# A change to a kernel

A Trainium2 kernel in raw Bass. Each change is traced through the code before it is run; then its result is given, and at the end why.

## The inputs

From the reference program:

~~~python
kernel_name = 'mk_seq_postln_d2_jaxref_r8_462d90'
~~~

The reference program's inputs, by name, type and shape:

~~~text
L0_attn_x: float32 [4, 1024, 128]
L0_attn_gamma: float32 [128]
L0_attn_w_q: float32 [128, 1024]
L0_attn_w_kv: float32 [128, 2048]
L0_attn_null_kv: float32 [16, 4, 64]
L0_attn_q_scale: float32 [64]
L0_attn_k_scale: float32 [64]
L0_attn_w_out: float32 [1024, 128]
L0_ffn_router_w: float32 [8, 128]
L0_ffn_gate_w: float32 [8, 352, 128]
L0_ffn_up_w: float32 [8, 352, 128]
L0_ffn_down_w: float32 [8, 128, 352]
L1_attn_q_weight: float32 [128, 16, 8]
L1_attn_v_weight: float32 [128, 16, 8]
L1_attn_out_w: float32 [128, 128]
L1_attn_out_b: float32 [128]
L1_ffn_gate_w: float32 [128, 16]
L1_ffn_gate_b: float32 [16]
L1_ffn_shared_wg: float32 [128, 64]
L1_ffn_shared_wu: float32 [128, 64]
L1_ffn_shared_wd: float32 [64, 128]
L1_ffn_experts_wg: float32 [16, 128, 64]
L1_ffn_experts_wu: float32 [16, 128, 64]
L1_ffn_experts_wd: float32 [16, 64, 128]
~~~

## The kernel

This version passes the check below. Parts that the changes do not touch are left out, as marked.

~~~python
from contextlib import ExitStack
import numpy as np
import concourse.bass as bass
from concourse import mybir
F32 = mybir.dt.float32
BF16 = mybir.dt.bfloat16
I32 = mybir.dt.int32
U32 = mybir.dt.uint32
ALU = mybir.AluOpType
ACT = mybir.ActivationFunctionType
AX = mybir.AxisListType
P = 128
NB, SEQ, D = 4, 1024, 128
TT = SEQ // P
H, DH = 16, 64
NNULL = 2
HG = 4
NG = H // HG
TURNS = NB * NG
KW = HG * DH
NKEY = SEQ + NNULL
# ... lines 22 to 29 left out
EPS = 1e-5
CREDIT = 1
# ... lines 32 to 34 left out
CH = NB * P
# ... lines 36 to 42 left out
TAB = HG * NKT + TT * HG
# ... lines 44 to 46 left out
def constants():
    sl = slopes()
    p = np.arange(P)[:, None, None]
    jt = np.arange(TT)
# ... lines 51 to 63 left out
    selr = np.zeros((4, 2, 3, 4, 2, DH), np.float32)
# ... lines 65 to 74 left out
    blk = np.zeros((P, P), np.float32)
    for h in range(H1):
        blk[h * DH1:(h + 1) * DH1, h * DH1:(h + 1) * DH1] = DH1 ** -0.5
    rank = np.concatenate([np.tile(E0 - np.arange(E0), NB), np.tile(E1 - np.arange(E1), NB)])
# ... lines 79 to 87 left out
def build(nc, a, out):
    ctx = ExitStack()
    with ctx:
        def sb(name, shape, dt=F32, scope=ctx):
            return scope.enter_context(nc.sbuf_tensor(name, shape, dt))
        def ps(name, shape, dt=F32, scope=ctx):
            return scope.enter_context(nc.psum_tensor(name, shape, dt))
        X = sb("X", [P, TT, NB, D])
        idf = sb("idf", [P, P])
        idb = sb("idb", [P, P], BF16)
        rank = sb("rank", [P, NB * (E0 + E1)])
        half = sb("half", [P, 2, 64])
        rw0 = sb("rw0", [P, E0])
        w1q = sb("w1q", [P, 2, D])
        ow1 = sb("ow1", [P, D])
        xn = sb("xn", [P, NB, D])
        zero = sb("zero", [P, D])
        st_zy = ctx.enter_context(nc.semaphore("st_zy"))
        st_z, zero_ok = ctx.enter_context(nc.semaphore("st_z")), ctx.enter_context(nc.semaphore("zero_ok"))
# ... lines 107 to 143 stand in the diff
        yg = nc.dram_tensor("yg", (E0 * FULL + GAP, D), F32).ap()
        spent = []
        with ExitStack() as sc:
            def s1(name):
                spent.append(nc.alloc_semaphore(name))
                return spent[-1]
            wt = sb("wts", [P, 2, 3 * KW], F32, sc)
            wo = sb("wo", [P, 2, 2, D], F32, sc)
            tabs = sb("tabs", [P, NG, TAB], F32, sc)
            GK = sb("GK", [P, NKEY], BF16, sc)
            E = sb("E", [P, TT, 2, 2, DH], BF16, sc)
            selr = sb("selr", [6 * HG, 4, P], BF16, sc)
            nvt = sb("nvt", [NNULL, NG, KW], F32, sc)
            nkT = sb("nkT", [P, 2 * NG, NNULL], F32, sc)
            scl = sb("scl", [P, 3], F32, sc)
            sums = sb("sums", [P, 2, 32], F32, sc)
# ... lines 160 to 162 left out
            w1qt = sb("w1qt", [P, D], F32, sc)
            w1v = sb("w1v", [P, D], F32, sc)
            w1m = sb("w1m", [P, D], F32, sc)
            blk = sb("blk", [P, D], F32, sc)
            nks = sb("nks", [H * NNULL, 2, DH], F32, sc)
            nk2 = sb("nk2", [H * NNULL, 2, DH], F32, sc)
            nkss = sb("nkss", [H * NNULL, 2], F32, sc)
            gam = sb("gam", [P, 1], F32, sc)
            xnt = nc.dram_tensor("xnt", (P, NB, TT, P), F32).ap()
            xnst = sb("xnst", [P, 2, NB, P], F32, sc)
            xT = sb("xT", [P, 2, NKEY], F32, sc)
# ... lines 174 to 182 left out
            RT = sb("RT", [6 * HG, SEQ], BF16, sc)
            GQ = sb("GQ", [P, 2, 2, SEQ], BF16, sc)
            QT = sb("QT", [P, 2, 2, SEQ], F32, sc)
            KT = sb("KT", [P, 2, 2, NKEY], F32, sc)
            V = sb("V", [P, 2, NKT, KW], F32, sc)
            Psum = sb("Psum", [P, 2, 2, SEQ], F32, sc)
            Pr = [sb(f"P{i}", [P, 2, NQ[i + 1]], F32, sc) for i in range(4)]
            OT = sb("OT", [P, 2, SEQ], F32, sc)
            rden = sb("rden", [P, 2, 4, 4], F32, sc)
            part = sb("part", [P, 2, 2, 4, D], F32, sc)
# ... lines 193 to 204 stand in the diff
            sq_ok, bd_ok, rn_ok, r_ok, e_ok = s1("sq_ok"), s1("bd_ok"), s1("rn_ok"), s1("r_ok"), s1("e_ok")
            tab_ok, nk_ok = s1("tab_ok"), s1("nk_ok")
            qk, exp_ok, cut, pv, add_ok, ot_ok = s1("qk"), s1("exp_ok"), s1("cut"), s1("pv"), s1("add_ok"), s1("ot_ok")
            summed, x_sum = s1("summed"), s1("x_sum")
# ... lines 209 to 212 left out
            AT = {"P00": "0b", "P01": "0b", "P02": "1b", "P03": "2a", "N0": "3b", "T0": "4b", "V3": "4b", "P10": "5a", "P11": "5b",
# ... lines 214 to 216 left out
            BANK = dict(zip(AT, (0, 1, 1, 0, 0, 0, 1, 1, 0, 1, 0, 1, 0, 1, 0, 1, 1, 0, 0, 1, 0, 1, 1, 0, 1, 0, 0, 1)))
            PREP = tuple(AT)
            PROJ = (("P00", "P01", "P02", "P03"), ("P10", "P11", "P12", "P13"))
            NORMS, TURNED, EDGE, ROOTS = ("N0", "N1"), ("T0", "T1"), ("E0", "E1"), ("R0", "R1")
# ... lines 221 to 225 left out
            def prepared(n, k):
                return len(PREP) * n + PREP.index(k) + 1
            def emptied(n, k):
                same = [j for j in PREP if BANK[j] == BANK[k]]
                return len(same) * n + same.index(k) + 1
            def formed(t, p, j):
# ... lines 232 to 268 stand in the diff
                def clear(t):
                    sp.dma_start(xg.rearrange("(t p r) d -> p t r d", t=TURNS, p=P)[:, bass.ds(t, 1)].rearrange("p t r d -> p (t r) d"),
# ... lines 271 to 294 stand in the diff
                    bank = BANK[k]
                    t = n - 1
                    if not alone and k in PAIR_BEFORE:
                        p, j = PAIR_BEFORE[k]
# ... lines 299 to 301 left out
                    before = [j for j in PREP[:PREP.index(k)] if BANK[j] == bank]
                    if before:
                        pe.wait_ge(prep_ev[bank], emptied(n, before[-1]))
                    elif not isinstance(n, int) or n:
                        pe.wait_ge(prep_ev[bank], emptied(n - 1, SPREAD[1][2 + bank]))
                def project(n, r, lap, c, j, alone):
# ... lines 308 to 316 stand in the diff
                    free_for_prep(n, k, alone)
                    pe.wait_ge(sq_ok, 8 * n + 4 * c + 4)
                    for j in range(4):
                        last = nc.tensor.matmul(W[BANK[k]][32 * j:32 * j + 32, :], sums[:, j % 2, :], sq[:, j, :], start=True, stop=True)
                    last.then_inc(prep_mm, 1)
                def norms_turned(n, c, alone):
                    k = TURNED[c]
                    free_for_prep(n, k, alone)
                    pe.wait_ge(prep_ev[BANK[NORMS[c]]], emptied(n, NORMS[c]))
                    for u in range(4):
                        last = nc.tensor.transpose(W[BANK[k]][:, u * P:(u + 1) * P], rows_n[:, u * P:(u + 1) * P], idf[:])
                    last.then_inc(prep_mm, 1)
                def vals(n, r, j, alone):
                    k = VALS[j]
                    free_for_prep(n, k, alone)
# ... lines 332 to 338 stand in the diff
                    last.then_inc(prep_mm, 1)
                def edges(n, c, alone):
                    k = EDGE[c]
                    free_for_prep(n, k, alone)
                    pe.wait_ge(e_ok, 14 * n + 7 * c + 7)
                    w = W[BANK[k]][:].bitcast(BF16).rearrange("p (a n) -> p a n", a=2)
                    for p in range(2):
                        for u in range(4):
                            last = nc.tensor.transpose(w[:, p, u * P:(u + 1) * P], E[:, 4 * c + u, p].rearrange("p a d -> p (a d)"), idb[:])
                    last.then_inc(prep_mm, 1)
                def roots(n, r, c, alone):
                    k = ROOTS[c]
                    free_for_prep(n, k, alone)
                    pe.wait_ge(r_ok, 10 * n + 5 * c + 5)
                    w = W[BANK[k]][:].bitcast(BF16)
# ... lines 354 to 360 stand in the diff
                    free_for_prep(n, k, alone)
                    if j == 0:
                        pe.wait_ge(prep_ev[BANK[ROOTS[c]]], emptied(n, ROOTS[c]))
                    nc.tensor.matmul(W[BANK[k]][:], selr[:, j, :], RT[:, 512 * c:512 * c + 512], start=True, stop=True).then_inc(prep_mm, 1)
                def prepare(n, r, lap, at, alone=False):
                    for c in range(2):
                        for j in range(4):
                            if AT[PROJ[c][j]] == at:
                                project(n, r, lap, c, j, alone)
# ... lines 370 to 384 left out
                def scores(t, r, p, jt):
# ... lines 386 to 390 left out
                    if jt == 0:
                        for k in SPREAD[1][2 * p:2 * p + 2]:
                            pe.wait_ge(prep_ev[BANK[k]], emptied(t, k))
                    lag = 2 if jt >= 6 else 1
                    for c in range(0, n, 512):
                        w = min(512, n - c)
                        for hh in range(2):
                            d = slice(hh * DH, (hh + 1) * DH)
                            if c == 0:
                                pe.wait_ge(exp_ok, 2 * STEPS * t + 2 * (STEPS + s - lag) + hh + 1)
# ... lines 401 to 409 left out
                def values(t, r, p, jt):
                    s = p * NKT + jt
                    m = min(P, NKEY - jt * P)
                    if s == 0:
                        pe.wait_ge(prep_ev[BANK["R0"]], emptied(t, "R0"))
                        pe.wait_ge(prep_ev[BANK["V2"]], emptied(t, "V2"))
                    if jt == 0:
                        pe.wait_ge(ot_ok, CREDIT + 4 * t + 2 * p)
# ... lines 418 to 427 left out
                def masses(t, p, ahead):
# ... lines 429 to 438 left out
                    last.then_inc(out_mm, 1)
                def masses_turned(t, p, ahead):
# ... lines 441 to 449 left out
                    last.then_inc(out_mm, 1)
                def outputs(t, r, lap, p, half_, ahead):
                    if half_ == 0 and p == 0:
                        pe.wait_ge(ld_wo[r], 16 * (lap + 1))
# ... lines 454 to 459 left out
                    pe.wait_ge(ot_ok, CREDIT + 4 * t + 2 * p + half_ + 1)
                    hold(pe)
                    for u in range(4):
                        at = half_ * 512 + u * P
                        for hh in range(2):
                            d = slice(hh * DH, (hh + 1) * DH)
                            last = nc.tensor.matmul(W[hh][:, u * P:(u + 1) * P], OT[d, p, at:at + P], wo[d, r, p, :], start=True, stop=True)
                            if u == 3:
                                last.then_inc(out_mm, 1)
                def turn(t, r, lap, ahead):
                    past = not isinstance(t, int) or t
                    for s in range(STEPS):
# ... lines 472 to 486 left out
                        elif past:
# ... lines 488 to 492 left out
                        if ahead:
                            prepare(t + 1, 1 - r, lap + r, f"{s}b")
                def finish(t, r):
                    values(t, r, 1, NKT - 1)
                    masses(t, 1, False)
# ... lines 498 to 526 stand in the diff
                    turn(2 * i + 2, 0, i + 1, True)
                turn(TURNS - 1, 1, TURNS // 2 - 1, False)
# ... lines 529 to 535 stand in the diff
                    act.wait_ge(prep_mm, prepared(n, k))
                    if not isinstance(n, int) or n:
                        act.wait_ge(prep_ev[BANK[SPREAD[c][j]]], emptied(n - 1, SPREAD[c][j]))
                    hold(act)
                    nc.scalar.copy(raw[:, c, j, :], W[BANK[k]][:]).then_inc(prep_ev[BANK[k]], 1)
                def square(n, c, j):
                    k = PROJ[c][j]
                    act.wait_ge(prep_ev[BANK[k]], emptied(n, k))
                    if c == 1:
                        act.wait_ge(prep_mm, prepared(n, NORMS[0]))
                    elif not isinstance(n, int) or n:
                        act.wait_ge(prep_mm, prepared(n - 1, NORMS[1]))
                    hold(act)
                    nc.scalar.activation(sq[:, j, :], raw[:, c, j, :], ACT.Square).then_inc(sq_ok, 1)
                def edges_out(n, r, c):
                    k = EDGE[c]
                    act.wait_ge(prep_mm, prepared(n, k))
                    nc.scalar.copy(GQ[:, r, :, 512 * c:512 * c + 512],
                                   W[BANK[k]][:].bitcast(BF16).rearrange("p (a n) -> p a n", a=2)).then_inc(prep_ev[BANK[k]], 1)
# ... lines 555 to 562 left out
                def weights(t, r, p, jt):
# ... lines 564 to 568 left out
                    if jt == 0:
                        act.wait_ge(out_mm, formed(t - 1, p, 0))
# ... lines 571 to 576 left out
                    for hh in range(2):
                        act.wait_ge(qk, 2 * STEPS * t + 2 * s + hh + 1)
                        hold(act)
                        nc.scalar.activation(probs(p, jt)[0:m, hh, 0:n], S[hh][0:m, at:at + n], ACT.Exp,
                                             bias=keyb[0:m, r, (2 * p + hh) * NKT + jt:(2 * p + hh) * NKT + jt + 1]).then_inc(exp_ok, 1)
                def pair_out(t, p):
                    act.wait_ge(pv, STEPS * t + STEPS + (p + 1) * NKT)
                    act.wait_ge(out_mm, formed(t - 1, p, 5))
                    for k in range(2):
                        hold(act)
                        nc.scalar.copy(OT[:, p, k * 512:(k + 1) * 512], O[:, k * 512:(k + 1) * 512]).then_inc(ot_ok, 1)
                def turn(t, r, ahead):
                    for s in range(STEPS):
                        weights(t, r, s // NKT, s % NKT)
                        if s == 0 and (not isinstance(t, int) or t):
                            pair_out(t - 1, 1)
                        if ahead:
# ... lines 594 to 613 stand in the diff
                    turn(2 * i + 2, 0, True)
                turn(TURNS - 1, 1, False)
                pair_out(TURNS - 1, 1)
            @block.vector
            def _(dve):
                credit(dve, *out_ev)
                dve.sem_inc(add_ok, PAST_ADD)
                dve.sem_inc(x_sum, PAST_SUM)
                def rows_out(n, c):
                    k = NORMS[c]
                    dve.wait_ge(prep_mm, prepared(n, k))
                    nc.vector.tensor_copy(rows_n[:], W[BANK[k]][:]).then_inc(prep_ev[BANK[k]], 1)
                def norms_out(n, c):
                    k = TURNED[c]
                    dve.wait_ge(prep_mm, prepared(n, k))
# ... lines 629 to 633 left out
                    nc.vector.tensor_scalar(nm[:, c, :, 0:2 * HG].rearrange("p u (j h) -> p u j h", j=4), w[:, :, :, 0:2], 1e-24, None,
                                            ALU.max).then_inc(prep_ev[BANK[k]], 1)
                def vals_out(n, r, j):
                    k = VALS[j]
                    dve.wait_ge(prep_mm, prepared(n, k))
                    nc.vector.tensor_copy(V[:, r, 2 * j:2 * j + 2, :].rearrange("p a n -> p (a n)"), W[BANK[k]][:]).then_inc(prep_ev[BANK[k]], 1)
                def parts(n, c):
                    dve.wait_ge(rn_ok, 8 * n + 4 * c + 4)
                    if not isinstance(n, int) or n:
                        dve.wait_ge(prep_mm, prepared(n - 1, ROOTS[c]))
# ... lines 644 to 648 left out
                    nc.vector.tensor_tensor(heads(ee[:, 0]), rn[:, c, :, 0:2 * HG].rearrange("p u (j h) -> p u j h", j=4)[:, :, 0:4:2],
                                            heads(rn[:, c, :, 2 * HG:]), ALU.mult).then_inc(e_ok, 1)
# ... lines 651 to 653 left out
                    nc.vector.tensor_tensor(ee[:, 1].rearrange("p u h -> p (u h)"),
                                            tabs[:, bass.ds(n % NG, 1), ga:ga + 4 * HG].rearrange("p a n -> p (a n)"),
                                            ee[:, 0].rearrange("p u h -> p (u h)"), ALU.subtract).then_inc(e_ok, 1)
                    for k in range(2):
                        dve.wait_ge(r_ok, rk + 2 * k + 1)
                        hold(dve)
                        nc.vector.tensor_tensor(rres[:, k], own if k == 0 else rres[:, 0], R[:, at:at + 4, :, k], ALU.subtract).then_inc(r_ok, 1)
                        dve.wait_ge(e_ok, ek + 2 * k + 2)
                        hold(dve)
                        nc.vector.tensor_copy(E[:, at:at + 4, :, :, k], heads(ee[:, k + 1])).then_inc(e_ok, 1)
# ... lines 664 to 668 left out
                        nc.vector.tensor_tensor(heads(ee[:, k + 2]), heads(ee[:, k + 1]), E[:, at:at + 4, :, :, k], ALU.subtract).then_inc(e_ok, 1)
                    dve.wait_ge(e_ok, ek + 6)
                    hold(dve)
                    nc.vector.tensor_copy(E[:, at:at + 4, :, :, 2], heads(ee[:, 3])).then_inc(e_ok, 1)
                def roots_out(n, r, c):
                    k = ROOTS[c]
                    dve.wait_ge(prep_mm, prepared(n, k))
                    if c == 0:
                        nc.vector.tensor_copy(V[0:NNULL, r, NKT - 1, :], W[BANK[k]][0:NNULL, KW:2 * KW])
                    nc.vector.tensor_copy(RT[:, 512 * c:512 * c + 512], W[BANK[k]][0:6 * HG, 0:256].bitcast(BF16)).then_inc(prep_ev[BANK[k]], 1)
                def scale(n, r, c, j):
                    k = SPREAD[c][j]
                    dve.wait_ge(prep_mm, prepared(n, k))
                    dve.wait_ge(prep_ev[BANK[PROJ[c][j]]], emptied(n, PROJ[c][j]))
                    hold(dve)
                    if j % 2 == 0:
                        nc.vector.scalar_tensor_tensor(QT[:, r, j // 2, 512 * c:512 * c + 512], raw[:, c, j, :], scl[:, 2:3], W[BANK[k]][:],
                                                       ALU.mult, ALU.mult).then_inc(prep_ev[BANK[k]], 1)
# ... lines 687 to 709 left out
                def add(t, p, jt):
# ... lines 711 to 719 left out
                    nc.vector.tensor_tensor(x, x, probs(p, jt)[0:m, :, 0:NQ[jt]], ALU.add).then_inc(add_ok, 1)
                def masses_out(t, p):
                    dve.wait_ge(out_mm, formed(t, p, 0))
                    hold(dve)
                    nc.vector.tensor_copy(rows_d[:], W[0][:]).then_inc(out_ev[0], 1)
                def shares_out(t, p):
                    dve.wait_ge(out_mm, formed(t, p, 1))
                    hold(dve)
                    nc.vector.reciprocal(rden[:, p], W[1][:].rearrange("p (u j x) -> p u j x", u=4, j=4)[:, :, :, 0]).then_inc(out_ev[1], 1)
                def outputs_out(t, p, half_):
                    for hh in range(2):
                        dve.wait_ge(out_mm, formed(t, p, 2 + 2 * half_ + hh))
# ... lines 732 to 735 left out
                        nc.vector.tensor_tensor(part[:, half_, hh], W[hh][:].rearrange("p (u d) -> p u d", u=4),
                                                rden[:, p, :, 2 * half_ + hh].unsqueeze(2).broadcast_to([P, 4, D]),
                                                ALU.mult).then_inc(out_ev[hh], 1)
                def gather(t, p, half_):
# ... lines 740 to 743 left out
                    nc.vector.tensor_tensor(part[:, half_, 0], part[:, half_, 0], part[:, half_, 1], ALU.add).then_inc(summed, 1)
# ... lines 745 to 747 left out
                    nc.vector.tensor_tensor(x, x, part[:, half_, 0], ALU.add).then_inc(x_sum, 1)
                def turn(t, r, ahead):
                    past = not isinstance(t, int) or t
                    for s in range(STEPS):
# ... lines 752 to 777 left out
                        if late:
                            add(t, (s - 1) // NKT, (s - 1) % NKT)
                def finish(t):
                    add(t, 1, NKT - 1)
# ... lines 782 to 787 left out
                        gather(t, 1, half_)
                nc.vector.memset(zero[:], 0.0).then_inc(zero_ok, 1)
                nc.vector.memset(half[:, 0, :], -0.5)
# ... lines 791 to 804 stand in the diff
                dve.wait_ge(scale_ok, 1)
                nc.vector.tensor_scalar(sums[:, 0, 2:4], sums[:, 0, 0:2], scl[:, 2:3], scl[:, 2:3], ALU.mult, ALU.mult).then_inc(consts, 1)
                nc.vector.tensor_tensor(nks[:, 1, :], nks[:, 0, :], nks[:, 0, :], ALU.mult).then_inc(null_ss, 1)
                dve.wait_ge(null_ss, 1)
                nc.vector.tensor_reduce(nkss[:, 0:1], nks[:, 1, :], AX.X, ALU.add).then_inc(null_ss, 1)
                dve.wait_ge(null_ss, 2)
                nc.vector.tensor_scalar(nkss[:, 0:1], nkss[:, 0:1], 1e-24, None, ALU.max).then_inc(null_ss, 1)
# ... lines 812 to 817 stand in the diff
                nc.vector.tensor_copy(w1q[:, 1, :], S[1][:, 0:D]).then_inc(m_ok, 1)
# ... lines 819 to 824 stand in the diff
                    turn(2 * i + 2, 0, True)
                turn(TURNS - 1, 1, False)
                finish(TURNS - 1)
            @block.gpsimd
            def _(pool):
                def tables(n, r):
                    pool.wait_ge(exp_ok, 2 * STEPS * n)
                    hold(pool)
                    nc.gpsimd.tensor_copy(keyb[:, r], tabs[:, bass.ds(n % NG, 1), 0:HG * NKT].rearrange("p a n -> p (a n)")).then_inc(tab_ok, 1)
                    nc.gpsimd.tensor_copy(KT[:, r, :, 0:NNULL], nkT[:, bass.ds((n % NG) * 2, 2), :]).then_inc(nk_ok, 1)
                def root(n, c, u):
                    if u == 0:
                        pool.wait_ge(prep_ev[BANK[TURNED[c]]], emptied(n, TURNED[c]))
# ... lines 838 to 841 left out
                    nc.gpsimd.tensor_tensor(rn[:, c, u], nm[:, c, u], powers, ALU.pow).then_inc(rn_ok, 1)
# ... lines 843 to 846 left out
                def cut_future(t, p, jt):
                    s = p * NKT + jt
                    m = min(P, NKEY - jt * P)
                    w = min(P - (NNULL if jt == 0 else 0), NQ[jt])
                    pool.wait_ge(exp_ok, 2 * STEPS * t + 2 * STEPS + 2 * s + 2)
                    hold(pool)
                    own = probs(p, jt)[0:m, :, 0:w]
                    nc.gpsimd.affine_select(own, own, [[0, 2], [1, w]], ALU.is_ge, 0.0, base=NNULL if jt == 0 else 0,
                                            channel_multiplier=-1).then_inc(cut, 1)
                def turn(t, r, ahead):
                    past = not isinstance(t, int) or t
                    if ahead:
                        tables(t + 1, 1 - r)
                    for s in range(STEPS):
                        cut_future(t, s // NKT, s % NKT)
# ... lines 862 to 872 stand in the diff
                nc.gpsimd.tensor_copy(KT[:, 0, :, 0:NNULL], nkT[:, 0:2, :]).then_inc(nk_ok, 1)
                for s in range(STEPS):
                    prepare(0, s)
                turn(0, 0, True)
                for i in range(TURNS // 2 - 1):
                    turn(2 * i + 1, 1, True)
                    turn(2 * i + 2, 0, True)
                turn(TURNS - 1, 1, False)
# ... lines 881 to 896 left out
        def first_of(dve, vals, top, eq, key, mkey, hot, s, n, rk, w):
            shape = [P, NB, w]
            nc.vector.tensor_reduce(top, vals, AX.X, ALU.max).then_inc(s, 1)
# ... lines 900 to 902 left out
            nc.vector.tensor_tensor(key, eq, rk, ALU.mult).then_inc(s, 1)
            dve.wait_ge(s, 5 * n + 3)
            nc.vector.tensor_reduce(mkey, key, AX.X, ALU.max).then_inc(s, 1)
            dve.wait_ge(s, 5 * n + 4)
            nc.vector.tensor_tensor(hot, key, mkey.unsqueeze(2).broadcast_to(shape), ALU.is_equal).then_inc(s, 1)
        with ExitStack() as sc:
# ... lines 909 to 915 stand in the diff
            jays = routes[:, E0 + TT * NB:E0 + TT * NB + NBLK]
            below = routes[:, E0 + TT * NB + NBLK:].rearrange("p (e f) -> p e f", e=E0)
            tri = sb("tri", [P, 2, P], BF16, sc)
            xts = sb("xts0", [P, 2, CH], F32, sc)
# ... lines 920 to 931 left out
            which = sb("which", [P, 3, NBLK], F32, sc)
# ... lines 933 to 962 left out
            def since(engine, sem, n, scale=1):
                if not isinstance(n, int) or n > 0:
                    engine.wait_ge(sem, scale * n)
            @block.sync
            def _(sp):
                for dst, src in ((routes, "c_route"), (tri, "c_tri")):
                    sp.dma_start(dst[:], a[src].bitcast(dst.dtype)).then_inc(ld_r, 16)
# ... lines 970 to 974 left out
                for dst, src in ((gw1, "gw1"), (uw1, "uw1"), (dw1, "dw1"), (sel1, "c_sel1")):
                    sp.dma_start(dst[:], a[src].bitcast(dst.dtype)).then_inc(ld_3, 16)
                sp.wait_ge(cnt, 9)
                sp.wait_ge(put, 16 * TT * NB)
                sp.wait_ge(st_zy, 16 * TURNS)
# ... lines 980 to 999 left out
            def _(pe):
                def turned(c):
                    pe.wait_ge(norms[c % 2].done, nr(c) + 1)
                    if c >= 2:
                        pe.wait_ge(t_ok, c - 1)
                    for b in range(NB):
                        last = nc.tensor.transpose(T[c % 2][:, b * P:(b + 1) * P], X[:, c, b, :], idf[:])
                    last.then_inc(t_mm, 1)
# ... lines 1008 to 1103 left out
            def _(dve):
# ... lines 1105 to 1110 left out
                def place_of(c):
                    dve.wait_ge(rk_mm, c + 1)
                    dve.wait_ge(hold_ok, c + 1)
                    nc.vector.tensor_tensor(spot[:, 0], RK[c % 2][:, 0:NB * E0].rearrange("p (b e) -> p b e", b=NB),
                                            held[:].unsqueeze(1).broadcast_to([P, NB, E0]), ALU.add).then_inc(rk_ok, 1)
                    dve.wait_ge(rk_ok, c + 1)
                    nc.vector.tensor_tensor(spot[:, 1], spot[:, 0], hot0[:, c % 2], ALU.mult).then_inc(spot_ok, 1)
                    nc.vector.tensor_tensor(held[:], held[:], TOT[c % 2][:, 0:E0], ALU.add).then_inc(hold_ok, 1)
                    dve.wait_ge(spot_ok, c + 1)
                    with nc.allow_low_precision("row numbers"):
                        nc.vector.tensor_reduce(place[:, c, :], spot[:, 1], AX.X, ALU.add).then_inc(dst_ok, 1)
# ... lines 1122 to 1135 left out
                nc.vector.tensor_tensor(count[:], held[:], eoff, ALU.subtract).then_inc(cnt, 1)
# ... lines 1137 to 1140 left out
                nc.vector.tensor_reduce(blocks_of[:], over[:], AX.X, ALU.add).then_inc(cnt, 1)
                dve.wait_ge(cnt, 3)
                nc.vector.tensor_tensor(cums[:], blocks_of[:].unsqueeze(1).broadcast_to([P, E0, E0]), below, ALU.mult).then_inc(cnt, 1)
                dve.wait_ge(cnt, 4)
                nc.vector.tensor_reduce(cum[:], cums[:], AX.X, ALU.add).then_inc(cnt, 1)
# ... lines 1146 to 1150 left out
                nc.vector.tensor_reduce(which[:, 0, :], past[:, 0], AX.X, ALU.add).then_inc(cnt, 1)
                dve.wait_ge(cnt, 7)
                nc.vector.tensor_reduce(which[:, 1, :], past[:, 1], AX.X, ALU.add)
                nc.vector.scalar_tensor_tensor(which[:, 2, :], which[:, 0, :], float(FULL // P), jays, ALU.mult, ALU.add).then_inc(cnt, 1)
                dve.wait_ge(cnt, 8)
                nc.vector.tensor_scalar(e_of[:], which[:, 0, :], float(E0 - 1), None, ALU.min)
                nc.vector.tensor_tensor(r_of[:], which[:, 2, :], which[:, 1, :], ALU.subtract).then_inc(cnt, 1)
                for k in range(2):
                    nc.vector.memset(HP[k][KB0[-1][1]:P, (NK0 - 1) * P:NK0 * P], 0.0)
                def step(s, ph, lap):
                    if real(s + 1):
# ... lines 1162 to 1165 left out
                        nc.vector.tensor_tensor(hid[:, k, :], sg[:, k, :], U[k][:, 0:I0], ALU.mult).then_inc(hid_ok, 1)
# ... lines 1167 to 1173 left out
            def _(pool):
                def put_chunk(c):
                    pool.wait_ge(dst_ok, c + 1)
                    for b in range(NB):
                        nc.gpsimd.indirect_dma_start(xg, bass.IndirectOffsetOnAxis(place[:, c, b:b + 1], 0), X[:, c, b, :], None).then_inc(put, 16)
                pool.wait_ge(st_z, 16 * TURNS)
                for c in range(4):
                    norms[c % 2].pool(pool, nr(c))
                for c in range(TT):
                    if c + 4 < TT:
                        norms[c % 2].pool(pool, nr(c + 4))
                    put_chunk(c)
# ... lines 1186 to 1192 stand in the diff
            comb1 = sb("comb1", [3 * NE1, 2, CH], BF16, sc)
            xts = sb("xts", [P, CH], F32, sc)
            sg = sb("sg", [P, 2, CH], F32, sc)
            hid = sb("hid", [P, 2, CH], F32, sc)
            ys = sb("ys", [P, CH], F32, sc)
# ... lines 1198 to 1217 left out
            wt = sb("wt", [P, 3, NB, NE1], F32, sc)
# ... lines 1219 to 1225 left out
            W = ps("W3", [P, 2, CH], F32, sc)
# ... lines 1227 to 1247 left out
            def slots(after, second, second_end):
# ... lines 1249 to 1258 left out
            def _(sp):
                for c in range(TT):
                    sp.wait_ge(norm1.done, n4(c) + 1)
                    sp.dma_start(out[:, c], X[:, c]).then_inc(st_out, 16)
# ... lines 1263 to 1565 left out
def credit(engine, *signals):
    for signal in signals:
        engine.sem_inc(signal, CREDIT)
def hold(engine):
    engine.nop(nofuse=True)
def layout(x):
# ... lines 1572 to 1578 left out
        for k, (at, rows) in enumerate(KB0):
# ... lines 1580 to 1589 left out
    return {
        "x": f(x["L0_attn_x"].reshape(NB, TT, P, D).transpose(2, 1, 0, 3)),
        "gamma": f(x["L0_attn_gamma"].reshape(P, 1)),
        "q_scale": f(np.tile(x["L0_attn_q_scale"], 2).reshape(P, 1)), "k_scale": f(np.tile(x["L0_attn_k_scale"], 2).reshape(P, 1)),
# ... lines 1594 to 1620 left out
~~~

## The check

Each version is built for the chip and then run in the instruction-level simulator with its race detector on. The run must end, and the outputs must be finite and agree with the reference within bounds. A version can fail by a data race, a semaphore race, a deadlock, NaN or inf, wrong values, a read of memory that it has not written, or a refusal by the build. The simulator fills memory that was never written with NaN and refuses most reads of bytes that still belong to an earlier tile.

## Change 1, to the kernel above

~~~diff
--- before.py
+++ after.py
@@ -107,37 +107,41 @@
         def chunk(t, c):
             return t[:, bass.ds(c, 1), :, :].rearrange("p a b d -> p (a b) d")
         class Norm:
-            def __init__(self, name):
+            def __init__(self, name, slots=1):
                 s = lambda n: ctx.enter_context(nc.semaphore(f"{name}_{n}"))
+                self.slots = slots
                 self.stats, self.mean, self.var, self.root, self.done = (
                     s("stats"), s("mean"), s("var"), s("root"), s("done"))
-                self.stat, self.mv = sb(f"{name}_stat", [P, NB, 6]), sb(f"{name}_mv", [P, NB, 2])
-                self.vareps, self.rstd = sb(f"{name}_vareps", [P, NB]), sb(f"{name}_rstd", [P, NB])
+                self.stat, self.mv = sb(f"{name}_stat", [P, slots, NB, 6]), sb(f"{name}_mv", [P, slots, NB, 2])
+                self.vareps, self.rstd = sb(f"{name}_vareps", [P, slots, NB]), sb(f"{name}_rstd", [P, slots, NB])
+            def slot(self, n):
+                return n % self.slots if self.slots > 1 else 0
             def vector_stats(self, dve, src, n):
                 for b in range(NB):
-                    last = nc.vector.bn_stats(self.stat[:, b, :], src[:, b, :])
+                    last = nc.vector.bn_stats(self.stat[:, self.slot(n), b, :], src[:, b, :])
                 last.then_inc(self.stats, 1)
                 dve.wait_ge(self.stats, n + 1)
                 hold(dve)
                 for b in range(NB):
-                    last = nc.vector.bn_aggr(self.mv[:, b, :], self.stat[:, b, :])
+                    last = nc.vector.bn_aggr(self.mv[:, self.slot(n), b, :], self.stat[:, self.slot(n), b, :])
                 last.then_inc(self.mean, 1)
                 dve.wait_ge(self.mean, n + 1)
-                nc.vector.tensor_scalar(self.vareps[:], self.mv[:, :, 1], EPS, None, ALU.add).then_inc(self.var, 1)
+                nc.vector.tensor_scalar(self.vareps[:, self.slot(n)], self.mv[:, self.slot(n), :, 1], EPS, None, ALU.add).then_inc(self.var, 1)
             def vector_apply(self, dve, src, dst, n):
                 dve.wait_ge(self.root, n + 1)
                 for b in range(NB):
-                    last = nc.vector.tensor_scalar(dst[:, b, :], src[:, b, :], self.mv[:, b, 0:1],
-                                                   self.rstd[:, b:b + 1], ALU.subtract, ALU.mult)
+                    last = nc.vector.tensor_scalar(dst[:, b, :], src[:, b, :], self.mv[:, self.slot(n), b, 0:1],
+                                                   self.rstd[:, self.slot(n), b:b + 1], ALU.subtract, ALU.mult)
                 last.then_inc(self.done, 1)
             def vector(self, dve, src, dst, n):
                 self.vector_stats(dve, src, n)
                 self.vector_apply(dve, src, dst, n)
             def pool(self, pool, n):
                 pool.wait_ge(self.var, n + 1)
-                nc.gpsimd.tensor_tensor(self.rstd[:], self.vareps[:], half[:, 0, 0:NB], ALU.pow).then_inc(self.root, 1)
+                nc.gpsimd.tensor_tensor(self.rstd[:, self.slot(n)], self.vareps[:, self.slot(n)], half[:, 0, 0:NB], ALU.pow).then_inc(self.root, 1)
         norm = Norm("norm")
         norm1 = Norm("norm1")
+        first = Norm("first", TT)
         NBLK = 40
         FULL = NB * SEQ
         xg = nc.dram_tensor("xg", (E0 * FULL + GAP, D), F32).ap()
@@ -193,12 +197,12 @@
             S = [ps(f"S{i}", [P, SEQ], F32, sc) for i in range(2)]
             O = ps("O", [P, SEQ], F32, sc)
             W = [ps(f"W{i}", [P, 512], F32, sc) for i in range(2)]
-            ld_x, ld_w, ld_c, ld_f = s1("ld_x"), s1("ld_w"), s1("ld_c"), s1("ld_f")
+            ld_x, ld_w, ld_c, ld_f = [s1(f"ld_x{b}") for b in range(NB)], s1("ld_w"), s1("ld_c"), s1("ld_f")
             ld_xw, ld_wo = [s1(f"ld_xw{i}") for i in range(2)], [s1(f"ld_wo{i}") for i in range(2)]
             consts = s1("consts")
             scale_ok, null_ss, null_rn, null_k, null_t, null_te = (
                 s1("scale_ok"), s1("null_ss"), s1("null_rn"), s1("null_k"), s1("null_t"), s1("null_te"))
-            st_xn, xnt_mm, xnt_ok = s1("st_xn"), s1("xnt_mm"), s1("xnt_ok")
+            st_xn, xnt_mm, xnt_ok, ld_rows = s1("st_xn"), s1("xnt_mm"), s1("xnt_ok"), s1("ld_rows")
             g_mm, g_ok, m_mm, m_ok = s1("g_mm"), s1("g_ok"), s1("m_mm"), s1("m_ok")
             prep_mm, prep_ev = s1("prep_mm"), [s1(f"prep_ev{i}") for i in range(2)]
             out_mm, out_ev = s1("out_mm"), [s1(f"out_ev{i}") for i in range(2)]
@@ -232,37 +236,23 @@
                 return PAST_OUT + 12 * t + 6 * p + j + 1
             def stored(t, p, bank, j):
                 return CREDIT + 6 * t + 3 * p + j
-            first = [norm, norm1]
+            AHEAD = 4
+            AT_LAPS = {6: (2, 3), 9: (4, 5), 13: (6, 7)}
+            DVE_LAPS = {4: (2, 3), 9: (4, 5), 13: (6, 7)}
+            ACT_LAPS = {7: (2, 3), 10: (4, 5), 14: (6, 7)}
+            def half_of(h):
+                return X[:, 4 * (h % 2):4 * (h % 2) + 4, h // 2, :]
             xns0 = [xn[:], Psum[:, 1, 0, 0:CH].rearrange("p (b d) -> p b d", b=NB)]
             def bcast(ap, shape):
                 return ap.broadcast_to(shape)
             block = sc.enter_context(nc.Block())
             @block.sync
             def _(sp):
-                credit(sp, st_xn)
-                sp.dma_start(idf[:], a["c_idf"]).then_inc(ld_f, 16)
-                sp.dma_start(gam[:], a["gamma"]).then_inc(ld_f, 16)
-                for c in range(TT):
-                    sp.dma_start(X[:, c], a["x"][:, c]).then_inc(ld_x, 16)
-                for dst, src in ((idb, "c_idb"), (rank, "c_rank"), (tabs, "c_tab"), (GK, "c_gk"), (E, "c_edge"), (selr, "c_selr")):
-                    sp.dma_start(dst[:], a[src].bitcast(dst.dtype)).then_inc(ld_c, 16)
-                sp.dma_start(scl[:, 0:1], a["q_scale"]).then_inc(ld_c, 16)
-                sp.dma_start(scl[:, 1:2], a["k_scale"]).then_inc(ld_c, 16)
-                sp.dma_start(sums[:], a["c_pair"]).then_inc(ld_c, 16)
-                sp.dma_start(nks[:, 0, :], a["null_k"]).then_inc(ld_c, 16)
-                sp.dma_start(nvt[:], a["null_v"]).then_inc(ld_c, 16)
-                for dst, src in ((w1q[:, 0, :], "w1_q"), (ow1[:], "w1_o"), (rw0[:], "rw0"),
-                                 (w1qt[:], "w1_q_t"), (w1v[:], "w1_v"), (blk[:], "c_blk")):
-                    sp.dma_start(dst, a[src]).then_inc(ld_w, 16)
-                with sp.Fori(0, TT // 2) as i:
-                    for r in range(2):
-                        c = 2 * i + r
-                        sp.wait_ge(xnt_ok, CREDIT + c + 1)
-                        sp.dma_start(xnt[:, :, bass.ds(c, 1), :].rearrange("p b a n -> p (b a) n"), xnst[:, r]).then_inc(st_xn, 16)
-                sp.wait_ge(st_xn, CREDIT + 16 * TT)
-                def load_rows(n, r):
-                    sp.dma_start(xT[:, r, NNULL:NKEY].rearrange("p (c n) -> p c n", n=P),
-                                 xnt[:, bass.ds(n // NG, 1)].rearrange("p a c n -> p (a c) n")).then_inc(ld_xw[r], 16)
+                def load_batch(b):
+                    sp.dma_start(X[:, :, b, :], a["x"][:, :, b, :]).then_inc(ld_x[b], 16)
+                def load_rows(b):
+                    sp.dma_start(xT[:, b % 2, NNULL:NKEY].rearrange("p (c n) -> p c n", n=P), xnt[:, b]).then_inc(ld_rows, 16)
+                def load_weights(n, r):
                     sp.dma_start(wt[:, r, :], a["w_qkv"][:, bass.ds(n % NG, 1), :].rearrange("p a n -> p (a n)")).then_inc(ld_xw[r], 16)
                 def load_out(n, r):
                     sp.dma_start(wo[:, r], a["w_out"][:, bass.ds((n % NG) * 2, 2), :]).then_inc(ld_wo[r], 16)
@@ -271,24 +261,45 @@
                                  zero[:].unsqueeze(1).broadcast_to([P, ZR, D])).then_inc(st_z, 16)
                     sp.dma_start(yg.rearrange("(t p r) d -> p t r d", t=TURNS, p=P)[:, bass.ds(t, 1)].rearrange("p t r d -> p (t r) d"),
                                  zero[:].unsqueeze(1).broadcast_to([P, ZR, D])).then_inc(st_zy, 16)
-                for r in range(2):
-                    load_rows(r, r)
-                    load_out(r, r)
+                load_batch(0)
+                sp.dma_start(idf[:], a["c_idf"]).then_inc(ld_f, 16)
+                sp.dma_start(gam[:], a["gamma"]).then_inc(ld_f, 16)
+                load_weights(0, 0)
+                sp.dma_start(scl[:, 0:1], a["q_scale"]).then_inc(ld_c, 16)
+                sp.dma_start(scl[:, 1:2], a["k_scale"]).then_inc(ld_c, 16)
+                sp.dma_start(sums[:], a["c_pair"]).then_inc(ld_c, 16)
+                sp.dma_start(nks[:, 0, :], a["null_k"]).then_inc(ld_c, 16)
+                sp.dma_start(nvt[:], a["null_v"]).then_inc(ld_c, 16)
+                load_batch(1)
+                for dst, src in ((idb, "c_idb"), (tabs, "c_tab"), (selr, "c_selr"), (rank, "c_rank"), (GK, "c_gk"), (E, "c_edge")):
+                    sp.dma_start(dst[:], a[src].bitcast(dst.dtype)).then_inc(ld_c, 16)
+                for dst, src in ((w1q[:, 0, :], "w1_q"), (ow1[:], "w1_o"), (rw0[:], "rw0"),
+                                 (w1qt[:], "w1_q_t"), (w1v[:], "w1_v"), (blk[:], "c_blk")):
+                    sp.dma_start(dst, a[src]).then_inc(ld_w, 16)
+                load_batch(2)
+                load_batch(3)
+                load_weights(1, 1)
+                load_out(0, 0)
+                load_out(1, 1)
+                for h in range(AHEAD, TT):
+                    sp.wait_ge(xnt_ok, h + 1)
+                    sp.dma_start(xnt[:, h // 2, 4 * (h % 2):4 * (h % 2) + 4, :], xnst[:, h % 2]).then_inc(st_xn, 16)
                 sp.wait_ge(zero_ok, 1)
                 clear(TURNS - 2)
                 clear(TURNS - 1)
-                with sp.Fori(0, TURNS // 2 - 1) as i:
-                    for r in range(2):
-                        t = 2 * i + r
-                        sp.wait_ge(prep_mm, prepared(t, ROOTS[0]))
-                        load_rows(t + 2, r)
-                        clear(t)
-                        sp.wait_ge(out_mm, formed(t, 1, 5))
-                        load_out(t + 2, r)
+                sp.wait_ge(st_xn, 16 * (TT - AHEAD))
+                for t in range(TURNS - 2):
+                    r = t % 2
+                    sp.wait_ge(prep_mm, prepared(t, ROOTS[0]))
+                    load_weights(t + 2, r)
+                    if t in (NG - 1, 2 * NG - 1):
+                        load_rows(t // NG + 2)
+                    clear(t)
+                    sp.wait_ge(out_mm, formed(t, 1, 5))
+                    load_out(t + 2, r)
             LDC, LDW = 16 * 11, 16 * 6
             @block.tensor
             def _(pe):
-                credit(pe, xnt_mm)
                 pe.sem_inc(pv, STEPS)
                 pe.sem_inc(out_mm, PAST_OUT)
                 def free_for_prep(n, k, alone):
@@ -308,9 +319,13 @@
                     k = PROJ[c][j]
                     free_for_prep(n, k, alone)
                     if c == 0 and j == 0:
-                        pe.wait_ge(ld_xw[r], 32 * (lap + 1))
+                        pe.wait_ge(ld_xw[r], 16 * (lap + 1))
+                    if n < NG // 2 * AHEAD and n % NG == 0:
+                        pe.wait_ge(xnt_ok, 2 * (n // NG) + c + 1)
+                    elif n % NG == 0 and c == 0 and j == 0:
+                        pe.wait_ge(ld_rows, 16 * (n // NG - AHEAD // 2 + 1))
                     at = (j % 2) * KW + (j // 2) * P
-                    nc.tensor.matmul(W[BANK[k]][:], wt[:, r, at:at + P], xT[:, r, NNULL + 512 * c:NNULL + 512 * c + 512],
+                    nc.tensor.matmul(W[BANK[k]][:], wt[:, r, at:at + P], xT[:, n // NG % 2, NNULL + 512 * c:NNULL + 512 * c + 512],
                                      start=True, stop=True).then_inc(prep_mm, 1)
                 def norms(n, c, alone):
                     k = NORMS[c]
@@ -332,7 +347,7 @@
                     for i in range(2):
                         o = W[BANK[k]][:, i * KW:(i + 1) * KW]
                         jt = 2 * j + i
-                        last = nc.tensor.matmul(o, xT[:, r, jt * P:(jt + 1) * P], wt[:, r, 2 * KW:], start=True, stop=jt > 0)
+                        last = nc.tensor.matmul(o, xT[:, n // NG % 2, jt * P:(jt + 1) * P], wt[:, r, 2 * KW:], start=True, stop=jt > 0)
                         if jt == 0:
                             nc.tensor.matmul(o, idf[0:NNULL, :], nvt[:, bass.ds(n % NG, 1), :].rearrange("k a n -> k (a n)"),
                                              start=False, stop=True)
@@ -354,7 +369,7 @@
                     for u in range(4):
                         last = nc.tensor.transpose(w[0:6 * HG, u * P:(u + 1) * P], R[:, 4 * c + u].rearrange("p a b -> p (a b)"), idb[:])
                     if c == 0:
-                        last = nc.tensor.matmul(W[BANK[k]][0:NNULL, KW:2 * KW], xT[:, r, SEQ:NKEY], wt[:, r, 2 * KW:], start=True, stop=True)
+                        last = nc.tensor.matmul(W[BANK[k]][0:NNULL, KW:2 * KW], xT[:, n // NG % 2, SEQ:NKEY], wt[:, r, 2 * KW:], start=True, stop=True)
                     last.then_inc(prep_mm, 1)
                 def spread(n, c, j, alone):
                     k = SPREAD[c][j]
@@ -498,29 +513,33 @@
                     masses_turned(t, 1, False)
                     outputs(t, r, 0, 1, 0, False)
                     outputs(t, r, 0, 1, 1, False)
+                def turned(h):
+                    pe.wait_ge(first.done, h + 1)
+                    if h >= 2:
+                        pe.wait_ge(xnt_ok, h - 1)
+                    for b in range(NB):
+                        last = nc.tensor.transpose(S[h % 2][:, b * P:(b + 1) * P], xns0[h % 2][:, b, :], idf[:])
+                    last.then_inc(xnt_mm, 1)
                 pe.wait_ge(ld_f, 32)
-                with pe.Fori(0, TT // 2) as i:
-                    for r in range(2):
-                        c = 2 * i + r
-                        pe.wait_ge(first[r].done, i + 1)
-                        pe.wait_ge(xnt_ok, CREDIT + 2 * i)
-                        for b in range(NB):
-                            last = nc.tensor.transpose(S[r][:, b * P:(b + 1) * P], xns0[r][:, b, :], idf[:])
-                        last.then_inc(xnt_mm, 1)
-                pe.wait_ge(ld_c, LDC)
-                pe.wait_ge(ld_w, LDW)
-                pe.wait_ge(xnt_ok, CREDIT + TT)
-                pe.wait_ge(null_k, 1)
-                nc.tensor.transpose(O[:, 0:H * NNULL], nk2[:].rearrange("p a d -> p (a d)"), idf[0:H * NNULL, 0:H * NNULL]).then_inc(null_t, 1)
-                nc.tensor.matmul(S[0][:, 0:D], w1q[:, 0, :], w1v[:], start=True, stop=True).then_inc(g_mm, 1)
-                pe.wait_ge(g_ok, 1)
-                nc.tensor.matmul(S[1][:, 0:D], w1qt[:], w1m[:], start=True, stop=True).then_inc(m_mm, 1)
-                pe.wait_ge(m_ok, 1)
-                pe.wait_ge(null_te, 2)
-                pe.wait_ge(consts, 3)
+                turned(0)
+                turned(1)
                 for s in range(STEPS + 1):
                     prepare(0, 0, 0, f"{s}a", True)
                     prepare(0, 0, 0, f"{s}b", True)
+                    if s == 2:
+                        pe.wait_ge(ld_c, LDC)
+                        pe.wait_ge(ld_w, LDW)
+                        pe.wait_ge(null_k, 1)
+                        nc.tensor.transpose(O[:, 0:H * NNULL], nk2[:].rearrange("p a d -> p (a d)"), idf[0:H * NNULL, 0:H * NNULL]).then_inc(null_t, 1)
+                        nc.tensor.matmul(S[0][:, 0:D], w1q[:, 0, :], w1v[:], start=True, stop=True).then_inc(g_mm, 1)
+                        pe.wait_ge(g_ok, 1)
+                        nc.tensor.matmul(S[1][:, 0:D], w1qt[:], w1m[:], start=True, stop=True).then_inc(m_mm, 1)
+                        pe.wait_ge(m_ok, 1)
+                        pe.wait_ge(null_te, 2)
+                        pe.wait_ge(consts, 3)
+                    for h in AT_LAPS.get(s, ()):
+                        turned(h)
+                pe.wait_ge(xnt_ok, TT)
                 turn(0, 0, 0, True)
                 for i in range(TURNS // 2 - 1):
                     turn(2 * i + 1, 1, i, True)
@@ -529,7 +548,7 @@
                 finish(TURNS - 1, 1)
             @block.scalar
             def _(act):
-                credit(act, xnt_ok, ot_ok)
+                credit(act, ot_ok)
                 act.sem_inc(exp_ok, 2 * STEPS)
                 def evict(n, c, j):
                     k = PROJ[c][j]
@@ -594,20 +613,29 @@
                             prepare(t + 1, 1 - r, s)
                         if s == NKT:
                             pair_out(t, 0)
+                def settled(h):
+                    act.wait_ge(xnt_mm, h + 1)
+                    if h < AHEAD:
+                        at = NNULL + 512 * (h % 2)
+                        to = xT[:, h // 2, at:at + 512].rearrange("p (b n) -> p b n", b=NB)
+                    else:
+                        to = xnst[:, h % 2]
+                        if h >= AHEAD + 2:
+                            act.wait_ge(st_xn, 16 * (h - AHEAD - 1))
+                    nc.scalar.activation(to, S[h % 2][:, 0:CH].rearrange("p (b n) -> p b n", b=NB), ACT.Copy,
+                                         scale=gam[:, 0:1]).then_inc(xnt_ok, 1)
                 act.wait_ge(ld_f, 32)
-                with act.Fori(0, TT // 2) as i:
-                    for r in range(2):
-                        c = 2 * i + r
-                        act.wait_ge(xnt_mm, CREDIT + c + 1)
-                        act.wait_ge(st_xn, CREDIT + 32 * i)
-                        nc.scalar.activation(xnst[:, r], S[r][:, 0:CH].rearrange("p (b n) -> p b n", b=NB), ACT.Copy,
-                                             scale=gam[:, 0:1]).then_inc(xnt_ok, 1)
-                act.wait_ge(null_t, 1)
-                src = O[:, 0:H * NNULL].rearrange("p (g h k) -> p g h k", g=2 * NG, h=2)
-                for hh in range(2):
-                    nc.scalar.copy(nkT[hh * DH:(hh + 1) * DH], src[hh * DH:(hh + 1) * DH, :, hh, :]).then_inc(null_te, 1)
+                settled(0)
+                settled(1)
                 for s in range(STEPS):
                     prepare(0, 0, s)
+                    if s == 2:
+                        act.wait_ge(null_t, 1)
+                        src = O[:, 0:H * NNULL].rearrange("p (g h k) -> p g h k", g=2 * NG, h=2)
+                        for hh in range(2):
+                            nc.scalar.copy(nkT[hh * DH:(hh + 1) * DH], src[hh * DH:(hh + 1) * DH, :, hh, :]).then_inc(null_te, 1)
+                    for h in ACT_LAPS.get(s, ()):
+                        settled(h)
                 turn(0, 0, True)
                 for i in range(TURNS // 2 - 1):
                     turn(2 * i + 1, 1, True)
@@ -791,14 +819,11 @@
                 nc.vector.memset(half[:, 1, :], 0.5).then_inc(consts, 1)
                 nc.vector.memset(ones[:], 1.0)
                 nc.vector.memset(xT[:, :, 0:NNULL], 0.0).then_inc(consts, 1)
-                dve.wait_ge(ld_x, 16 * TT)
-                with dve.Fori(0, TT // 2) as i:
-                    for r in range(2):
-                        first[r].vector_stats(dve, chunk(X, 2 * i + r), i)
-                    dve.wait_ge(xnt_mm, CREDIT + 2 * i)
-                    hold(dve)
-                    for r in range(2):
-                        first[r].vector_apply(dve, chunk(X, 2 * i + r), xns0[r], i)
+                dve.wait_ge(ld_x[0], 16)
+                for h in range(2):
+                    first.vector_stats(dve, half_of(h), h)
+                for h in range(2):
+                    first.vector_apply(dve, half_of(h), xns0[h], h)
                 dve.wait_ge(ld_c, LDC)
                 dve.wait_ge(ld_w, LDW)
                 nc.vector.scalar_tensor_tensor(scl[:, 2:3], scl[:, 0:1], ATT_SCALE, scl[:, 1:2], ALU.mult, ALU.mult).then_inc(scale_ok, 1)
@@ -812,6 +837,10 @@
                 dve.wait_ge(null_rn, 1)
                 nc.vector.tensor_scalar(nk2[:], nks[:, 0, :].unsqueeze(1).broadcast_to([H * NNULL, 2, DH]), nkss[:, 1:2], None,
                                         ALU.mult).then_inc(null_k, 1)
+                for h in range(2, TT):
+                    if h % 2 == 0:
+                        dve.wait_ge(ld_x[h // 2], 16)
+                    first.vector_stats(dve, half_of(h), h)
                 dve.wait_ge(g_mm, 1)
                 nc.vector.tensor_tensor(w1m[:], S[0][:, 0:D], blk[:], ALU.mult).then_inc(g_ok, 1)
                 dve.wait_ge(m_mm, 1)
@@ -819,6 +848,10 @@
                 for s in range(STEPS + 1):
                     prepare(0, 0, f"{s}a")
                     prepare(0, 0, f"{s}b")
+                    for h in DVE_LAPS.get(s, ()):
+                        dve.wait_ge(xnt_mm, h - 1)
+                        hold(dve)
+                        first.vector_apply(dve, half_of(h), xns0[h % 2], h)
                 turn(0, 0, True)
                 for i in range(TURNS // 2 - 1):
                     turn(2 * i + 1, 1, True)
@@ -862,11 +895,12 @@
                         if ahead:
                             prepare(t + 1, s)
                 pool.wait_ge(consts, 1)
-                with pool.Fori(0, TT // 2) as i:
-                    for r in range(2):
-                        first[r].pool(pool, i)
+                for h in range(2):
+                    first.pool(pool, h)
                 pool.wait_ge(null_ss, 3)
                 nc.gpsimd.tensor_tensor(nkss[:, 1:2], nkss[:, 0:1], half[0:H * NNULL, 0, 0:1], ALU.pow).then_inc(null_rn, 1)
+                for h in range(2, TT):
+                    first.pool(pool, h)
                 pool.wait_ge(ld_c, LDC)
                 pool.wait_ge(null_te, 2)
                 nc.gpsimd.tensor_copy(keyb[:, 0], tabs[:, 0, 0:HG * NKT]).then_inc(tab_ok, 1)
@@ -909,7 +943,7 @@
             def s3(name):
                 return ctx.enter_context(nc.semaphore(name))
             norms = [norm, norm1]
-            nr = lambda c: TT // 2 + c // 2
+            nr = lambda c: c // 2
             routes = sb("routes", [P, E0 + TT * NB + NBLK + E0 * E0], F32, sc)
             eoff = routes[:, 0:E0]
             steps = routes[:, E0:E0 + TT * NB]
@@ -1186,7 +1220,7 @@
         with ExitStack() as sc:
             def s4(name):
                 return ctx.enter_context(nc.semaphore(name))
-            n2, n3, n4 = (lambda c: TT + 2 * c), (lambda c: TT + 2 * c + 1), (lambda c: TT + c)
+            n2, n3, n4 = (lambda c: TT // 2 + 2 * c), (lambda c: TT // 2 + 2 * c + 1), (lambda c: TT // 2 + c)
             NP = len(PAIRS)
             yin = sb("yin", [P, 2, NB, D], F32, sc)
             XT = sb("XT", [P, 2, CH], F32, sc)
~~~

### Trace

1. Hunks in order.
- Norm: gains `slots`; tiles `stat`, `mv`, `vareps`, `rstd` get a slot axis; new instance `first` with 8 slots.
- Semaphores: `ld_x` becomes four, `ld_rows` is new.
- Constants: AHEAD=4, lap tables, `half_of`.
- SP: per-batch X loads; `xnt` used only for halves 4..7, through `xnst` and `st_xn`; `load_rows(b)` into `xT[:, b % 2]`; the turn loop is unrolled.
- PE: `project`, `vals`, `roots` index xT by `n // NG % 2`; `turned(h)` uses S[h%2], `xnt_mm`; the null work moves to lap 2.
- ACT: `settled(h)` writes xT or `xnst`.
- DVE: stats early, applies at laps 4, 9, 13.
- Pool: `first.pool`.
- Later phases: `nr`, `n2`, `n3`, `n4` counts shift.

2. Norm shapes and counts. `rstd[:, slot]` is [P,4], as is `half[:, 0, 0:NB]`; `mv[:, slot, b, 0:1]` is [P,1]. For `norm` and `norm1`, slot is 0. They no longer run in the first phase, so `nr(c) = c // 2` runs 0..3 on each, and `n4` starts at 4 = TT//2, as does `n2`. The counts agree. Growth is 1280 bytes per partition; the total cannot be formed from the printed lines.

3. Load counts. `ld_c` receives five small loads and six in the loop: 11, equal to LDC = 16*11. `ld_w` has six. `ld_f` has two, with waits at 32. Each `ld_x[b]` has one DMA and a wait of 16, so the mixing of partial counts cannot occur there. `ld_xw[r]` now gets 16 per lap and the wait is `16 * (lap + 1)`; the next load on r follows `prepared(t, ROOTS[0])`, after PE has met the previous wait. Closed.

4. First trips. DVE waits `ld_x[0]`, makes stats 0 and 1, and Pool raises root after `var`. DVE applies to `xn` and the Psum view. `turned(0)`, `turned(1)` fill S[0], S[1]; `settled` writes `xT[:, 0]` columns 2..513 and 514..1025. P00 waits `xnt_ok` 1, P10 waits 2. Readers of columns 0:NNULL come after the lap-2 wait `consts, 3`, and the memset gives consts 2. Closed.

5. Could the lap-2 matmul into S[1] meet `settled(1)` still reading? The matmul waits only for `g_ok`. P02 on bank 1, however, waits for `emptied(0, "P01")`, whose `evict` stands behind `settled(1)` in ACT's queue, which the Trainium skill's TensorE page calls strict FIFO. PE has passed P02 (lap 1b) before lap 2 ends. S[0] is covered by the P00 wait `xnt_ok` 1. `turned(2)` and `turned(3)` follow `g_ok` and `m_ok`.

6. Deadlock by laps.
- PE lap 2 needs `null_k`, then DVE's `g_ok`; DVE first makes stats 2..7, which need only the X loads. Pool reaches `null_rn` after roots 0 and 1, before the later roots.
- ACT gives `null_te` after its lap 2; PE already issued P00..P03. ACT's left-out `prepare` lines cannot be examined.
- DVE lap 4 applies 2 and 3 with `xnt_mm` 1 and 2, both met. PE lap 6 turns them; ACT lap 7 settles. DVE lap 9 wants `xnt_mm` 3 and 4, from PE lap 6. PE lap 9 wants `xnt_ok` 3 and 4, from ACT lap 7. ACT lap 10 settles 4 and 5. DVE and PE lap 13 want `xnt_mm` 5, 6 and `xnt_ok` 5, 6. ACT lap 14 settles 6 and 7.
- STEPS is 18, so lap 14 exists. No printed cycle.

7. xT reuse. Batch 0 serves n=0..3 in slot 0, batch 1 serves n=4..7 in slot 1. `load_rows(2)` is issued at t=3 after `prepared(3, ROOTS[0])`. The roots matmul at c=0 is the SEQ:NKEY reader, and the same wait already guarded overwriting of `wt` and xT; the left-out entries of AT hold the exact positions. Batch 3 goes to slot 1 at t=7. The DRAM source is complete because SP waits `st_xn` 64 first. Addresses and order against readers close.

8. `ld_rows` counts. n=8 waits for 16*(2-2+1)=16, n=12 for 32. Is `load_rows(2)` known to have landed when `load_rows(3)` is issued? SP issues the latter at t=7 after `prepared(7, ROOTS[0])`, and nothing before that waits on `ld_rows`. PE's n=8 wait is its first observation and also follows `prepared(7, ROOTS[0])`. So both DMAs can be adding to one semaphore under the wait for 16. In time there are four turns between, but no semaphore orders them. The suspicion stands.

9. `st_xn` counts. SP runs h=4..7: `sp.wait_ge(xnt_ok, h + 1)`, then a DMA from `xnst[:, h % 2]` with +16. ACT lap 10 performs `settled(4)` and `settled(5)` back to back, raising `xnt_ok` to 5 and 6; neither waits on `st_xn`. SP therefore starts DMA 4 (from xnst slot 0) and DMA 5 (slot 1) with no wait between on DMA 4's completion.
At lap 14 `settled(6)` does `act.wait_ge(st_xn, 16 * (h - AHEAD - 1))`, that is 16*(6-5)=16, then overwrites `xnst[:, 0]`, which DMA 4 reads.

10. Can the 16 come from DMA 5? The Trainium skill's DMA page states that completion is not FIFO per issuing engine, and that two DMAs in flight on one semaphore may fill each other's count; it asks for one semaphore per in-flight slot. A mixture of +1 increments from both DMAs can meet the wait while some of DMA 4 is unfinished. Being on the same SP queue does not order them.
The removed form waited `CREDIT + 32 * i` before either slot of lap i: at i=1 both earlier DMAs had to be complete, and at the first of these waits no third had been issued. That value was unambiguous; 16 is not.

11. Does another edge hide this? Between lap 10 and lap 14 ACT waits on `prep_mm` and `xnt_mm`. PE's `turned(6)` waits `xnt_ok` 5 and `first.done`; DVE waits `xnt_mm` 5. None derives from `st_xn`. SP's own `st_xn` wait, 64, comes after all four. So DMA 4's completion is not ordered before the wait for 16. For h=7 the wait is 32; DMA 6 can start only after `settled(6)` completes, so it too can be in flight then, and its increments can stand in for DMA 5's.

12. Remaining places. `xns0[1]` lies in Psum; PE's last read precedes the `xnt_ok` TT wait and turn 0's scores, on which `add` depends. `n < NG // 2 * AHEAD` is 8 with Python integers, since PE's turns are unrolled. X halves are read by DVE before `gather` adds to X, and DVE's own waits in between (as on `e_ok` in `parts`) cover those reads. These close.

13. Weighing. Data paths and lap order trace through. The faults are intermediate waits on semaphores shared by unordered DMAs: first `st_xn` at 16 (and 32), during preparation of turn 0, later `ld_rows` at 16. The structure holds on every schedule, though the actual overwrite needs a slow DMA. The forecast is a semaphore race reported at the `st_xn` wait; a data race on `xnst` is its consequence. The remaining doubt is whether the detector treats DMAs of one queue as ordered.

Verdict before the run: it fails with a semaphore race (chance of passing: 24 in 100).

### Result

The version failed with a semaphore race.

~~~text
SemaphoreRace: Activation (I-7743) waits for semaphore $136 st_xn >= 16, which can be met by SP (I-80) (incremented it to 16) and also by SP (I-82) (incremented it to 32): on hardware the wait may pass after either.
~~~

## Trying a fix

Steps 9 to 11 found it: Activation's `st_xn >= 16` is the wait in `settled(6)`; SP's I-80 and I-82 are the DMAs for h=4 and h=5, both in flight. The wait must count 32. Step 8's `ld_rows` slip needs ordering in `load_rows(3)`.

~~~diff
--- before.py
+++ after.py
@@ -252,4 +252,6 @@
                     sp.dma_start(X[:, :, b, :], a["x"][:, :, b, :]).then_inc(ld_x[b], 16)
                 def load_rows(b):
+                    if b > AHEAD // 2:
+                        sp.wait_ge(ld_rows, 16 * (b - AHEAD // 2))
                     sp.dma_start(xT[:, b % 2, NNULL:NKEY].rearrange("p (c n) -> p c n", n=P), xnt[:, b]).then_inc(ld_rows, 16)
                 def load_weights(n, r):
@@ -622,5 +624,5 @@
                         to = xnst[:, h % 2]
                         if h >= AHEAD + 2:
-                            act.wait_ge(st_xn, 16 * (h - AHEAD - 1))
+                            act.wait_ge(st_xn, 32 * ((h - AHEAD) // 2))
                     nc.scalar.activation(to, S[h % 2][:, 0:CH].rearrange("p (b n) -> p b n", b=NB), ACT.Copy,
                                          scale=gam[:, 0:1]).then_inc(xnt_ok, 1)
~~~

`settled(6)` and `settled(7)` both wait for 32. DMA 6 starts only after `settled(6)`, so its increments follow the counted ones. SP waits for `ld_rows` 16 before `load_rows(3)`, so that load's increments follow those PE counts. Both new waits count DMAs already issued, so no cycle appears, and no memory or semaphore is added. The remaining risk is a fault in a left-out lap or reader that the first message hid. Chance of passing: 85 in 100.

The patched version passed the check.

The pass confirms the patch as a whole (not run on a chip). It cures the `st_xn` fault but over-orders: `settled(6)` also waits for the other slot's store. "The wait must count 32" is too strong: one semaphore per slot allows 16. "DMAs already issued" is false for `st_xn`: the h=5 store is only enabled by then. The `ld_rows` wait, untested alone, is likely redundant.

## Why change 1 failed

The rule is in the Trainium skill's DMA page: completion is not FIFO per issuing engine, and DMAs in flight on one semaphore can fill each other's count. Before the change, the waits of each lap counted every store of the earlier laps, and the lap's own stores followed its first wait.

A chip could be harmed (not run): ACT could overwrite a slot still being read, storing wrong rows in `xnt`.

The trace in hindsight. Steps 9 to 11 decided it. Step 8 is likely false in "no semaphore orders them". Before t=7, SP also passes `sp.wait_ge(out_mm, formed(t, 1, 5))` at t=6. That count comes from turn 7, since `outputs` of turn 6, pair 1 waits for the `pair_out(t - 1, 1)` that ACT runs there, and likely after P00 of n=8 (at "0b") has met the `ld_rows` wait for 16; the exact laps are left out. The patched version adds a wait there, so its pass does not settle step 8 or step 13's "later `ld_rows` at 16". Step 13's doubt about DMAs of one queue is settled by the message for this wait: the increments of these two count as unordered. Steps 6 and 7 leaned on left-out lines; the pass closes them for the check.

To carry over. When a double-buffered store loop is retimed so that both slots' DMAs can be in flight, check every intermediate wait on their shared semaphore: a count of 16 with two stores issued does not identify which finished. Before calling a second such semaphore racy, follow all the issuing engine's other waits.
